# A change to a kernel

A Trainium2 kernel in raw Bass for eight cores. Each change is traced through the code before it is run; then its result is given, and at the end why.

## The inputs

From the reference program:

~~~python
kernel_name = 'mk_adaln_d1_jaxref_1024_7e81a6'
def setup_inputs(seed: int = 0):
    np.random.seed(seed)
    _w = jnp.asarray
    def _L0_attn_setup():
        import jax, jax.numpy as jnp
        import numpy as np
        K_HEADS = 16
        key = jax.random.key(seed)
        k1, k2 = jax.random.split(key)
        z = jax.random.normal(k1, (2, 2048, 1024), dtype=jnp.float32)
        W_qkv = jax.random.normal(k2, (3072, 1024), dtype=jnp.float32) * (1.0 / np.sqrt(1024))
        return {'z': z, 'W_qkv': W_qkv}
    _L0_attn_in = _L0_attn_setup()
    def _L0_ffn_setup():
        import jax, jax.numpy as jnp
        import numpy as np
        HIDDEN = 1024
        INNER = 4096
        def _weight_quant(w):
            scale = 1.0 / jnp.clip(jnp.mean(jnp.abs(w)), 1e-05)
            wq = jnp.clip(jnp.round(w * scale), -1.0, 1.0) / scale
            return w + jax.lax.stop_gradient(wq - w)
        def _act_quant(x):
            scale = 127.0 / jnp.clip(jnp.max(jnp.abs(x), axis=-1, keepdims=True), 1e-05)
            xq = jnp.clip(jnp.round(x * scale), -128.0, 127.0) / scale
            return x + jax.lax.stop_gradient(xq - x)
        def _bitlinear(x, w):
            return jnp.einsum('bsi,oi->bso', _act_quant(x), _weight_quant(w))
        key = jax.random.key(seed)
        k0, k1, k2, k3 = jax.random.split(key, 4)
        x = jax.random.normal(k0, (4, 2048, HIDDEN), dtype=jnp.float32)
        w_gate = jax.random.normal(k1, (INNER, HIDDEN), dtype=jnp.float32) / np.sqrt(HIDDEN)
        w_up = jax.random.normal(k2, (INNER, HIDDEN), dtype=jnp.float32) / np.sqrt(HIDDEN)
        w_down = jax.random.normal(k3, (HIDDEN, INNER), dtype=jnp.float32) / np.sqrt(INNER)
        return {'x': x, 'w_gate': w_gate, 'w_up': w_up, 'w_down': w_down}
    _L0_ffn_in = _L0_ffn_setup()
    _L0_c = _w((lambda *s: np.random.randn(*s).astype(np.float32) * 0.05)(8, 1024))
    _L0_wmod = _w((lambda *s: np.random.randn(*s).astype(np.float32) * 0.05)(1024, 6 * 1024) * (1024 ** -0.5))
    _d = {
        "L0_attn_z": _L0_attn_in["z"],
        "L0_attn_W_qkv": _L0_attn_in["W_qkv"],
        "L0_ffn_w_gate": _L0_ffn_in["w_gate"],
        "L0_ffn_w_up": _L0_ffn_in["w_up"],
        "L0_ffn_w_down": _L0_ffn_in["w_down"],
        "L0_c": _L0_c,
        "L0_wmod": _L0_wmod,
    }
    _x0 = _d["L0_attn_z"]
    _d["L0_attn_z"] = jax.random.normal(jax.random.fold_in(jax.random.key(seed), 1), (8, 2048, 1024), dtype=_x0.dtype)
    del _x0
    return _d
~~~

## The kernel

This version passes the check below. Parts that the changes do not touch are left out, as marked.

~~~python
import numpy as np
import concourse.bass as bass
import concourse.mybir as mybir
from collections import defaultdict, deque, namedtuple
from concourse.bass_utils import run_bass_kernel_spmd
# ... lines 6 to 11 stand in the diff
AX = mybir.AxisListType.X
D, T, NH, DH, NI = 1024, 2048, 16, 64, 4096
NP = NH // 2
NDB = D // 128
RND = 1.5 * 2.0 ** 23
EPS = 1e-5
ROOT = float(127 << 22)
TOP = 320.0
BANK_GAP = 4
NPT = 8
LAST = 32 * 16
# ... lines 23 to 25 left out
class Plan:
    def __init__(self):
        self.slots = []
        self.jobs = []
        self.jid = {}
        self.proj = defaultdict(list)
        self.av = defaultdict(list)
        self.rest = defaultdict(list)
        self.ln = defaultdict(list)
        self.qn = defaultdict(list)
        self.loads = defaultdict(list)
        self.parts = defaultdict(list)
        self.use = {}
        self.sqi = {}
# ... lines 40 to 46 stand in the diff
        return b, self.uses[b]
    def job(self, kind, a, b, c, n, cost, bank):
        j = len(self.jobs)
        self.jobs.append(Job(kind, a, b, c, n, cost, *self.bank(bank)))
        self.jid[(kind, a, b, c)] = j
        if kind == "qk":
            self.sqi[(a, b, c)] = len(self.sqi)
        return j
    def make(self):
        order = [("qk", 0, 1, 0), ("v", 0, 0, 0), ("v", 0, 1, 0),
                 ("qk", 0, 1, 1), ("nm", 0, 1, 0), ("v", 0, 2, 0), ("v", 0, 3, 0),
                 ("qk", 0, 1, 2), ("nm", 0, 1, 1), ("v", 0, 4, 0), ("v", 0, 5, 0),
                 ("qk", 0, 1, 3), ("nm", 0, 1, 2), ("v", 0, 6, 0), ("nm", 0, 1, 3),
                 ("qk", 0, 0, 0), ("v", 0, 7, 0), ("nm", 0, 0, 0)]
        size = {"qk": (8, 1.0), "nm": (1, 1.0), "v": (16, 0.5), "sc": (1, 0.5)}
        ends = [0.0] * 4
        for j, o in enumerate(order):
            self.job(*o, *size[o[0]], j % 4)
            ends[j % 4] = 1e-3 * j
            self.proj[("P", (0, 0, 0, 1, 1, 1, 1, 2, 2, 2, 2, 3, 3, 3, 3, 3, 3, 3)[j])].append(
                (j, 0, self.jobs[j].n))
# ... lines 68 to 74 stand in the diff
            st["due"] += n * cost
        def run(slot, budget):
            used = 0.0
            while used < budget:
                if st["cur"] is None:
                    if not queue:
                        return
                    if budget < 1e6 and st["now"] - min(ends[:2]) < BANK_GAP:
                        return
                    b = 1 if st["one"] or ends[1] < ends[0] else 0
                    st["cur"], st["at"] = self.job(*queue.popleft(), b), 0
                j = st["cur"]
                J = self.jobs[j]
                i0 = st["at"]
                while st["at"] < J.n and used < budget:
                    st["at"] += 1
                    used += J.cost
                    st["due"] -= J.cost
                self.proj[slot].append((j, i0, st["at"]))
                if st["at"] == J.n:
                    ends[J.bank] = st["now"] if budget < 1e6 else st["now"] + 1e-3 * st["ended"]
                    st["ended"] += 1
# ... lines 97 to 112 stand in the diff
        held = [False] * 4
        bgs = {"under": 0, "credit": 0, "ahead": 7, "n": 0}
        def part(slot, kind, m, k):
            if kind == "scale":
                put("sc", m, 0, 0, True)
                return True
# ... lines 119 to 128 stand in the diff
        def tick(slot, step, start):
# ... lines 130 to 136 stand in the diff
            if start:
                bgs["credit"] += 1
                bgs["ahead"] = start
            if bgs["credit"] and bg and bgs["under"] < 4 and not held[bgs["n"] % 4]:
                bgs["credit"] -= 1
                bgs["under"] += 1
                kind, m, k = bg.popleft()
                if kind in ("mean", "tern"):
                    b = bgs["n"] % 4
                    bgs["n"] += 1
                    held[b] = True
                    self.stg_uses[b] += 1
# ... lines 149 to 158 stand in the diff
                todo = [(c, 0, n) for n in ((1, 2), (3,), (), ())[q]]
            else:
                todo += [(c + 1, 1, n) for n in ((0,), (1,), (2, 3), ())[q]]
                todo += [(c + 1, 0, 0)] if q == 3 else []
            more = [((c + 1) // 2, 2 * q + u) for u in range(2)] if c % 2 and c + 1 < NP else []
            norm = None
            for t in todo:
                put("qk", *t)
                if norm:
                    put("nm", *norm)
                norm = t
# ... lines 170 to 176 left out
        side, qside, ready, x2 = deque(), deque(), set(), set()
        def ln_stage(slot):
# ... lines 179 to 181 left out
            if name == "scale3":
                ready.add(g)
            if name:
                self.ln[slot].append((g, name))
        def qn_stage(slot):
# ... lines 187 to 189 left out
            if name:
                self.qn[slot].append((g, name))
        def norm2(g, wide):
# ... lines 193 to 208 left out
            side.extend((g, names) for names in a)
# ... lines 210 to 214 left out
        def quant(g):
            qside.extend((g, n) for n in
                         ["comb", "", "maxT", "", "spread"] + ["q%d" % i for i in range(16)])
        avs = deque(range(LAST))
        step, began = 0, False
        while avs:
            s, slot = step, ("s", step)
            self.slots.append(slot)
            kt = s % 16
            if s < LAST:
# ... lines 225 to 228 left out
            while avs and (avs[0] // 16) * 16 + 5.5 + 0.76 * (avs[0] % 16) <= s and avs[0] <= s - 2:
                a = avs.popleft()
                self.av[slot].append(a)
                if a % 16 == 15:
                    rest.append(("divide", a // 16))
            if s < LAST:
                run(slot, st["due"] / max(1, 11 - kt))
            if rest:
                what, g = rest.popleft()
                self.rest[slot].append((what, g))
                if what == "divide":
                    rest.append(("add", g))
                else:
                    x2.add(g)
# ... lines 243 to 251 left out
            step += 1
        while rest:
            what, g = rest.popleft()
            self.rest[("end",)].append((what, g))
            if what == "divide":
                rest.append(("add", g))
# ... lines 258 to 260 left out
        def hook_a(slot, rate):
# ... lines 262 to 266 left out
            if bg or later:
                hooks[0] += 3
                bgs["credit"] += 1
                tick(slot, step + hooks[0], 4 if bg else None)
# ... lines 271 to 281 left out
        while bg or later:
# ... lines 283 to 302 left out
class View:
# ... lines 304 to 306 left out
    def wait_ge(self, sem, count):
        if self.seen.get(sem.name, 0) < count:
            self.eng.wait_ge(sem, count)
            self.seen[sem.name] = count
def build_nc():
    nc = bass.Bass("TRN2", target_bir_lowering=False)
    plan = Plan()
    def din(name, shape, dt=F32):
        return nc.dram_tensor(name, shape, dt, kind="ExternalInput").ap()
# ... lines 316 to 328 left out
    cst_d = din("cst", [128, 4])
    x2_d = nc.dram_tensor("x2d", [4 * NP * 128, 512], F32, kind="Internal").ap()
    td_d = nc.dram_tensor("td", [128, 32768], FP8, kind="Internal").ap()
    out_d = nc.dram_tensor("outT", [D, T], F32, kind="ExternalOutput").ap()
    base = -(-nc.sbuf_base // 32) * 32
    KB = 1024
    def at(name, kb, shape, dt):
        return nc.alloc_sbuf_tensor_at(name, shape, dt, offset=base + int(kb * KB))[:]
    ident = at("ident", 0, [128, 128], F32)
    onesf = at("ones_f", 0.5, [128, 128], F32)
    onesb = at("ones_b", 1, [128, 128], BF16)
    bswap = at("b_swap", 1.25, [128, 128], BF16)
    cst = at("cst_s", 1.5, [128, 4], F32)
    modv = at("modv", 1.53125, [128, 48], F32)
    avec = at("avec", 1.71875, [128, 8], F32)
    bvec = at("bvec", 1.75, [128, 8], F32)
    gav = at("gav", 1.78125, [128, 8], F32)
    gbv = at("gbv", 1.8125, [128, 8], F32)
    gtmp = at("gtmp", 1.84375, [128, 16], F32)
    bns = at("bns", 1.90625, [128, 4 * 12], F32)
# ... lines 349 to 354 stand in the diff
    sc1 = at("sc1", 2.625, [128, 8], F32)
    sc2 = at("sc2", 2.65625, [128, 8], F32)
    o = 3
    tg = at("tg", o, [128, 32768], FP8)
    tu = at("tu", o + 32, [128, 32768], FP8)
    xin = [at("xin%d" % i, (o, o, 145, 173)[i // 4] + 16 * (i // 4 == 1) + 4 * (i % 4),
              [128, 1024], F32) for i in range(16)]
    wm = [at("wm%d" % i, o + 32 + 4 * i if i < 6 else 67 + 4 * (i - 6) if i < 14 else
             (189, 199)[i - 14], [128, 1024], F32) for i in range(16)]
    cB = at("cB", o + 56, [128, 1024], F32)
    mjunk = at("mjunk", o + 60, [128, 1024], F32)
# ... lines 366 to 379 left out
    stg = [at("stg%d" % i, o + 4 * i, [128, 1024], F32) for i in range(4)]
# ... lines 381 to 386 left out
    tdo = [at("tdo%d" % i, o + 14 + i, [128, 1024], FP8) for i in range(2)]
# ... lines 388 to 432 left out
    sem = nc.alloc_semaphore
    d_const, d_const2, d_c = sem("d_const"), sem("d_const2"), sem("d_c")
    d_x = [sem("d_x%d" % i) for i in range(16)]
    d_wm = [sem("d_wm%d" % i) for i in range(16)]
    d_wqk = [sem("d_wqk%d" % i) for i in range(2)]
    d_wv = sem("d_wv")
    d_stg = [sem("d_stg%d" % i) for i in range(4)]
    d_td = [sem("d_td%d" % i) for i in range(2)]
    d_xr = [sem("d_xr%d" % i) for i in range(2)]
    d_x2 = [sem("d_x2_%d" % i) for i in range(2)]
    d_x2n = sem("d_x2n")
    d_dt = [sem("d_dt%d" % i) for i in range(4)]
    d_xo = [sem("d_xo%d" % i) for i in range(3)]
    d_out = [sem("d_out%d" % i) for i in range(3)]
    pe_turn, pe_proj, pe_score, pe_av = sem("pe_turn"), sem("pe_proj"), sem("pe_score"), sem("pe_av")
    pe_stat, pe_lnT, pe_lnS = sem("pe_stat"), sem("pe_lnT"), sem("pe_lnS")
    pe_gate, pe_up, pe_down = sem("pe_gate"), sem("pe_up"), sem("pe_down")
    pe_qT, pe_qS = sem("pe_qT"), sem("pe_qS")
    silu_c, x_sd, x_norm0, act_turn = sem("silu_c"), sem("x_sd"), sem("x_norm0"), sem("act_turn")
    act_sq, act_exp, act_cast, act_root = sem("act_sq"), sem("act_exp"), sem("act_cast"), sem("act_root")
    act_silu, act_abs, act_off, act_gq = sem("act_silu"), sem("act_abs"), sem("act_off"), sem("act_gq")
    own_v = sem("own_v")
    x_var, x_stat, turn_v, avec_done = sem("x_var"), sem("x_stat"), sem("turn_v"), sem("avec_done")
    mod_done, gav_done, gbv_done, vb_done = sem("mod_done"), sem("gav_done"), sem("gbv_done"), sem("vb_done")
    out = [sem("out%d" % i) for i in range(4)]
    km_done, div_done, x2_done = sem("km_done"), sem("div_done"), sem("x2_done")
    sum_done, scale_done = sem("sum_done"), sem("scale_done")
    ln_r, ln_max, lam_done, dg_done, hq_done = sem("ln_r"), sem("ln_max"), sem("lam_done"), sem("dg_done"), sem("hq_done")
    v_ty, v_gup, v_mab, v_comb, v_dg2, v_s2, v_vq, v_ot = (
# ... lines 462 to 469 stand in the diff
    def k_ready(c, n):
        J = jobs[jid[("qk", c, 1, n)]]
        return out[J.bank], J.use
    def v_ready(c, u):
        J = jobs[jid[("v", c // 2, u, 0)]]
        return out[J.bank], J.use
    def wm_slot(k):
        return k if k < 16 else k % 6
    def wm_count(k):
        return 16 * sum(wm_slot(i) == wm_slot(k) for i in range(k + 1))
# ... lines 480 to 482 left out
    def tensor_program():
        pe, te = View(nc.tensor), nc.tensor
        def turn(n):
            if n == 0:
                pe.wait_ge(x_norm0, 4)
            else:
                pe.wait_ge(x_normp, 4 * n)
            for db in range(8):
                b = db % 4
                if 8 * n + db >= 4:
                    p = 8 * n + db - 4
                    if p // 8 < 3 or p % 8 in ON_ACT[3]:
                        pe.wait_ge(act_turn, min(p, 24) + sum(i < p % 8 for i in ON_ACT[3]) * (p >= 24) + 1)
                    else:
                        pe.wait_ge(turn_v, sum(i not in ON_ACT[3] for i in range(p % 8)) + 1)
# ... lines 498 to 501 left out
                ins.then_inc(pe_turn, 1)
# ... lines 503 to 505 left out
        def proj(j, i0, i1):
            J = jobs[j]
# ... lines 508 to 518 left out
            elif J.kind == "nm":
# ... lines 520 to 523 left out
            elif J.kind == "v":
# ... lines 525 to 535 left out
            else:
                pe.wait_ge(sum_done, J.a + 1)
                take(J.bank, J.use)
                ins = te.matmul(bank[:, 0:1], onesf, mstat[:, 4 * J.a + 2:4 * J.a + 3],
# ... lines 540 to 542 left out
        def scores(s):
# ... lines 544 to 549 left out
            pe.wait_ge(q_done, 4 * c + q + 1)
# ... lines 551 to 570 left out
        def norm2(g, stage):
# ... lines 572 to 585 left out
            elif stage == "maxT":
# ... lines 587 to 592 left out
            elif stage == "spread":
# ... lines 594 to 599 left out
        def quant(g, stage):
# ... lines 601 to 607 left out
            elif stage == "spread":
# ... lines 609 to 614 left out
        def between(slot):
# ... lines 616 to 619 left out
            for piece in plan.proj[slot]:
                proj(*piece)
        def gate_up(g):
            pe.wait_ge(hq_done, g + 1)
            if g == 0:
                pe.wait_ge(act_exp, LAST)
            for i in range(16):
                b = i % 2
                if g == 0:
                    for m in range(2):
                        sb, use = plan.piece[("tern", m, 2 * i + 1)]
                        pe.wait_ge(stg_free[sb], use)
                if 16 * g + i >= 2:
                    pe.wait_ge(v_ty, 16 * g + i - 1)
                for o_ in range(2):
                    for db in range(8):
                        w = ((2 * i + o_) * 8 + db) * 128
                        ins = te.matmul(bankS(b)[:, o_ * 256:(o_ + 1) * 256], tg[:, w:w + 128],
# ... lines 638 to 642 left out
                for o_ in range(2):
                    for db in range(8):
                        w = ((2 * i + o_) * 8 + db) * 128
                        ins = te.matmul(bankS(2 + b)[:, o_ * 256:(o_ + 1) * 256], tu[:, w:w + 128],
# ... lines 647 to 679 left out
        for piece in plan.proj[("P", 0)]:
            proj(*piece)
# ... lines 682 to 685 left out
        for piece in plan.proj[("P", 1)]:
            proj(*piece)
        turn(3)
        pe.wait_ge(act_turn, 24)
        for piece in plan.proj[("P", 2)]:
            proj(*piece)
        pe.wait_ge(act_turn, 29)
        pe.wait_ge(turn_v, 3)
        for piece in plan.proj[("P", 3)]:
            proj(*piece)
        for slot in steps:
            s = slot[1]
            if s < LAST:
                for piece in plan.proj[("g", s)]:
                    proj(*piece)
# ... lines 701 to 703 left out
            for piece in plan.proj[slot]:
                proj(*piece)
# ... lines 706 to 722 left out
    def scalar_program():
        act, se = View(nc.scalar), nc.scalar
        def spread_out(x):
            var4 = bass.AP(bnm.tensor, 1, [[8, 128], [2, 4]])
            act.wait_ge(x_var, x + 1)
            se.activation(rstd[:, 12 * x:12 * x + 4], var4, AF.Sqrt,
                          bias=cst[:, 0:1]).then_inc(x_sd, 1)
        def turned(n):
            for db in ON_ACT[n]:
                act.wait_ge(pe_turn, 8 * n + db + 1)
                act.wait_ge(avec_done, 1)
                se.activation(hA[:, db * T + n * 512:db * T + (n + 1) * 512], bankS(db % 4),
                              AF.Identity, scale=avec[:, db:db + 1],
                              bias=modv[:, db:db + 1]).then_inc(act_turn, 1)
        def squares(j):
            J = jobs[j]
            if J.kind == "qk":
# ... lines 740 to 744 left out
                se.activation(sqn[sq % 2], bankP(J.bank), AF.Square).then_inc(act_sq, 1)
# ... lines 746 to 749 left out
        def norm2(g, stage):
            wide = g < 2
            j = int(stage[-1]) if stage[-1].isdigit() else 0
            if stage[:4] == "cast":
# ... lines 754 to 757 left out
                elif g:
                    act.wait_ge(lam_done, g)
                se.activation(lb[b], x2n[:, j * 512:(j + 1) * 512], AF.Copy)
                se.activation(lq[b], x2n[:, j * 512:(j + 1) * 512], AF.Square).then_inc(act_cast, 1)
            elif stage == "root":
                act.wait_ge(out[0], plan.use[("stat0", g)][1])
                se.activation(lvr, lvr, AF.Sqrt, bias=cst[:, 0:1]).then_inc(act_root, 1)
            elif stage[:6] == "affine" and not wide:
                act.wait_ge(cent, 4 * g + j + 1)
                act.wait_ge(vb_done, 1)
                for c in (2 * j, 2 * j + 1):
                    sl = x2n[:, c * 256:(c + 1) * 256]
                    ins = se.activation(sl, sl, AF.Identity, scale=bvec[:, c:c + 1],
                                        bias=modv[:, 24 + c:25 + c])
                ins.then_inc(aff, 1)
            elif stage[:4] == "size" and not wide:
# ... lines 774 to 778 left out
                se.activation(where[j], x2n[:, j * 512:(j + 1) * 512], AF.Abs).then_inc(siz, 1)
        def quant(g, stage):
            if stage[0] == "q":
                i = int(stage[1:])
                act.wait_ge(v_vq, 16 * g + i + 1)
                se.activation(vq[i % 2], vq[i % 2], AF.Identity, bias=cst[:, 1:2]).then_inc(act_off, 1)
                act.wait_ge(act_off, 16 * g + i + 1)
                se.activation(gq[g % 2][:, i * 1024:i * 1024 + 512], vq[i % 2], AF.Identity,
                              bias=cst[:, 2:3]).then_inc(act_gq, 1)
        def between(slot):
            for g, stage in plan.ln[slot]:
# ... lines 790 to 804 stand in the diff
                se.activation(sg[i % 3], gup[g % 2][:, i * 512:(i + 1) * 512],
                              AF.Abs).then_inc(act_abs, 1)
            for i in range(16):
                act.wait_ge(v_ty, 16 * g + i + 1)
                se.activation(sg[i % 3], sg[i % 3], AF.Silu).then_inc(act_silu, 1)
                if i:
                    size_of(i - 1)
                between(("A", g, i))
            size_of(15)
        se.dma_start(out=cst, in_=cst_d).then_inc(d_const, 16)
        se.dma_start(out=ident, in_=identf_d).then_inc(d_const, 16)
        act.wait_ge(d_const, 32)
        act.wait_ge(d_c, 16)
        se.activation(cB, cB, AF.Silu).then_inc(silu_c, 1)
        spread_out(0)
        act.wait_ge(x_stat, 1)
        for i in range(4):
            se.activation(xin[i], xin[i], AF.Identity, scale=rstd[:, 4 + i:5 + i],
                          bias=rstd[:, 8 + i:9 + i]).then_inc(x_norm0, 1)
# ... lines 824 to 834 left out
        for slot in steps:
            s = slot[1]
            if s < LAST:
# ... lines 838 to 841 left out
                se.activation(PT[s % NPT], psS[:, (s % 2) * 1024:(s % 2 + 1) * 1024], AF.Exp,
# ... lines 843 to 859 left out
    def vector_program():
        dve, ve = View(nc.vector), nc.vector
        own = [0]
        def then(ins):
            ins.then_inc(own_v, 1)
            own[0] += 1
        def wait_own():
            dve.wait_ge(own_v, own[0])
        def mod_dot(k):
            dve.wait_ge(d_wm[wm_slot(k)], wm_count(k))
            dve.wait_ge(silu_c, 1)
            dve.wait_ge(mod_done, k)
            ve.scalar_tensor_tensor(mjunk, wm[wm_slot(k)], 1.0, cB, ALU.mult, ALU.mult,
                                    accum_out=modv[:, k:k + 1]).then_inc(mod_done, 1)
        def gate_vec(dst, col, done):
            src = modv[:, col:col + 8]
            tq, uq = gtmp[:, 0:8], gtmp[:, 8:16]
            dve.wait_ge(mod_done, col + 8)
            ve.tensor_scalar(tq, src, 0.25, None, ALU.max)
            ve.tensor_scalar(uq, src, -0.25, None, ALU.min)
            then(ve.tensor_scalar(dst, src, 0.0, None, ALU.is_ge))
            wait_own()
            then(ve.tensor_sub(tq, tq, uq))
            wait_own()
            then(ve.tensor_mul(dst, dst, tq))
            wait_own()
            ve.tensor_add(dst, dst, uq).then_inc(done, 1)
        def stats(n):
            for i in range(4):
# ... lines 889 to 891 left out
                then(ve.bn_stats(bns[:, i * 12 + 6:i * 12 + 12], xs[:, 512:1024]))
# ... lines 893 to 901 left out
            then(ve.reciprocal(r[:, 4:8], r[:, 0:4]))
            wait_own()
            ve.scalar_tensor_tensor(r[:, 8:12], mu4, -1.0, r[:, 4:8], ALU.mult,
                                    ALU.mult).then_inc(x_stat, 1)
        def take_out(j):
            J = jobs[j]
            bank = bankP(J.bank)
            if J.kind == "qk":
                c, w, n = J.a, J.b, J.c
                if w:
                    dst = [Kz[c % 2][h][half(h), n * 512:(n + 1) * 512] for h in range(2)]
                    behind = (c - 2) * 64 + 63
                else:
                    dst = [Qz[(4 * c + n) % 3][h][half(h), :] for h in range(2)]
# ... lines 916 to 919 left out
                dve.wait_ge(fills, 8)
                ve.tensor_copy(dst[0], bank[half(0), :])
                ve.tensor_copy(dst[1], bank[half(1), :]).then_inc(out[J.bank], 1)
            elif J.kind == "nm":
                c, w, n = J.a, J.b, J.c
                dve.wait_ge(pe_proj, j + 1)
                dve.wait_ge(q_done, sum(jobs[i].kind == "nm" and not jobs[i].b for i in range(j)))
                if w:
                    ve.reduce_max(nkm[:, n:n + 1], bank, axis=AX).then_inc(out[J.bank], 1)
                    if n == 3:
                        dve.wait_ge(out[J.bank], J.use)
                        then(ve.reduce_max(nkm[:, 4:5], nkm[:, 0:4], axis=AX))
                        wait_own()
                        then(ve.tensor_scalar(nkm[:, 5:6].bitcast(I32), nkm[:, 4:5].bitcast(I32),
                                              0.5, ROOT, ALU.mult, ALU.add))
                        wait_own()
                        ve.tensor_scalar(nkm[:, 6 + c % 2:7 + c % 2], nkm[:, 5:6], -1.0, None,
                                         ALU.mult).then_inc(km_done, 1)
                else:
                    ve.tensor_scalar(yrt.bitcast(I32), bank.bitcast(I32), 0.5, ROOT,
                                     ALU.mult, ALU.add).then_inc(out[J.bank], 1)
            elif J.kind == "v":
                p, u = J.a, J.b
                dve.wait_ge(pe_proj, j + 1)
                dve.wait_ge(fills, 8)
                for i in range(2):
                    c = 2 * p + i
                    if c >= 3:
                        dve.wait_ge(pe_av, (c - 3) * 64 + 64)
                    dst = Vt[c % 3][:, u * 512:(u + 1) * 512].rearrange(
                        "p (k h e) -> p k h e", k=2, h=2)[:, :, :, 0:64]
                    src = bank.rearrange("p (k j h e) -> p k j h e", k=2, j=2, h=2)[:, :, i, :, :]
                    ins = ve.tensor_copy(dst, src)
                ins.then_inc(out[J.bank], 1)
            else:
                ms = mstat[:, 4 * J.a:4 * J.a + 4]
                dve.wait_ge(pe_proj, j + 1)
# ... lines 957 to 962 stand in the diff
                if i1 == jobs[j].n:
                    take_out(j)
        def finish(g):
            dve.wait_ge(pe_av, 16 * g + 16)
            then(ve.transpose(Dt[hi, :], psV[hi, :]))
            wait_own()
            then(ve.reciprocal(Dc[hi, :], Dt[hi, :].rearrange("p (j i) -> p j i", i=32)[:, :, 0]))
        def divide(g):
            wait_own()
            then(ve.transpose(Dt[hi, :].rearrange("p (j i) -> p j i", i=32),
                              Dc[hi, :].unsqueeze(2).broadcast_to([64, 32, 32])))
            wait_own()
            ve.tensor_tensor(Rt[lo, :], psA[lo, :], Dt[hi, 0:512], ALU.mult)
            ve.tensor_tensor(Rt[hi, :], psD[lo, :], Dt[hi, 512:1024],
                             ALU.mult).then_inc(div_done, 1)
        def add_residual(g):
# ... lines 979 to 983 left out
            ve.scalar_tensor_tensor(xr[b], Rt, gav[:, c:c + 1], xr[b], ALU.mult,
                                    ALU.add).then_inc(x2_done, 1)
        def norm2(g, stage):
# ... lines 987 to 990 left out
            if stage == "var":
                dve.wait_ge(pe_stat, 4 * g + 4)
                then(ve.tensor_scalar(lmu, bank[:, 0:256], 1.0 / D, None, ALU.mult))
                wait_own()
                then(ve.tensor_mul(lrs, lmu, lmu))
                wait_own()
                ve.scalar_tensor_tensor(lvr, bank[:, 256:512], 1.0 / D, lrs, ALU.mult,
                                        ALU.subtract).then_inc(out[0], 1)
            elif stage == "recip":
                dve.wait_ge(act_root, g + 1)
                then(ve.reciprocal(lrs, lvr))
                wait_own()
                ve.tensor_mul(lmu, lmu, lrs).then_inc(ln_r, 1)
            elif stage[:5] == "times" and g:
                dve.wait_ge(ln_r, g + 1)
                then(ve.tensor_tensor(xp, xp, bc3(lrs, 2), ALU.mult))
                times_at[j] = own[0]
            elif stage[:5] == "minus" and g:
                dve.wait_ge(own_v, times_at[j])
                ve.tensor_tensor(xp, xp, bc3(lmu, 2), ALU.subtract).then_inc(cent, 1)
            elif stage[:6] == "affine" and wide:
                dve.wait_ge(cent, 4 * g + j + 1)
                dve.wait_ge(vb_done, 1)
                for c in (2 * j, 2 * j + 1):
                    sl = x2n[:, c * 256:(c + 1) * 256]
                    ins = ve.tensor_scalar(sl, sl, bvec[:, c:c + 1], modv[:, 24 + c:25 + c],
                                           ALU.mult, ALU.add)
                ins.then_inc(aff, 1)
            elif stage[:4] == "size" and wide:
# ... lines 1020 to 1023 left out
                ve.scalar_tensor_tensor(where[j], h, -1.0, h, ALU.mult, ALU.max).then_inc(siz, 1)
            elif stage[:6] == "larger":
# ... lines 1026 to 1032 left out
            elif stage == "maxT":
# ... lines 1034 to 1038 left out
                then(ve.tensor_scalar(mm1, mm1, EPS, None, ALU.max))
                wait_own()
                then(ve.reciprocal(sc1[:, 0:2], mm1))
                wait_own()
                ve.tensor_scalar(sc1[:, 0:2], sc1[:, 0:2], 127.0, None, ALU.mult)
                dve.wait_ge(scale_done, 1)
                then(ve.tensor_scalar(sc1[:, 2:4], mm1, mstat[:, 0:1], 1.0 / 127.0,
                                      ALU.mult, ALU.mult))
                wait_own()
                dve.wait_ge(pe_lnS, g)
                for k in range(4):
                    ins = ve.tensor_scalar(dg1[:, k * 128:(k + 1) * 128], ident, sc1[:, k:k + 1],
                                           None, ALU.mult)
                ins.then_inc(dg_done, 1)
            elif stage == "spread":
                dve.wait_ge(pe_lnS, g + 1)
                then(ve.tensor_copy(alB[g % 2], bank[:, 256:512]))
                al_at[g] = own[0]
            elif stage[:5] == "scale":
                use = plan.use[("spread", g)][1]
                ins = ve.tensor_tensor(xp, xp, bc3(bank[:, 0:256], 2), ALU.mult)
# ... lines 1060 to 1062 left out
                else:
                    then(ins)
# ... lines 1065 to 1067 left out
                ins = ve.tensor_scalar(hq[g % 2][:, j * 512:(j + 1) * 512],
                                       x2n[:, j * 512:(j + 1) * 512], RND, RND, ALU.add,
# ... lines 1070 to 1073 left out
        def quant(g, stage):
# ... lines 1075 to 1079 left out
            elif stage == "maxT":
# ... lines 1081 to 1085 left out
                then(ve.tensor_scalar(m2, m2, EPS, None, ALU.max))
                wait_own()
                then(ve.reciprocal(s2, m2))
                wait_own()
                ve.tensor_scalar(s2, s2, 127.0, None, ALU.mult)
                then(ve.tensor_mul(gm, m2, m1[:, 2 * g:2 * g + 2]))
                wait_own()
                dve.wait_ge(scale_done, 3)
                then(ve.tensor_scalar(gm, gm, mstat[:, 4:5], mstat[:, 8:9], ALU.mult, ALU.mult))
                wait_own()
                then(ve.tensor_scalar(gm, gm, 1.0 / (127.0 * 127.0), None, ALU.mult))
                wait_own()
                dve.wait_ge(pe_qS, g)
                for k in range(4):
                    ins = ve.tensor_scalar(dg2[:, k * 128:(k + 1) * 128], ident,
                                           sc2[:, 2 + k:3 + k], None, ALU.mult)
                ins.then_inc(v_dg2, 1)
            elif stage == "spread":
# ... lines 1104 to 1106 left out
            elif stage:
# ... lines 1108 to 1111 left out
                ve.tensor_tensor(
                    vq[i % 2].rearrange("p (o t) -> p o t", o=2),
                    gup[g % 2][:, i * 512:(i + 1) * 512].rearrange("p (o t) -> p o t", o=2),
                    bc3(s2B, 2), ALU.mult).then_inc(v_vq, 1)
        def background(slot):
            for kind, m, k in plan.parts[slot]:
                if kind == "mean":
                    b, use = plan.piece[("mean", m, k)]
                    dve.wait_ge(d_stg[b], 16 * use)
                    ve.reduce_sum(macc[:, m * 32 + k:m * 32 + k + 1], stg[b], axis=AX,
                                  apply_absolute_value=True).then_inc(stg_free[b], 1)
                elif kind == "sum":
                    b, use = plan.piece[("mean", m, 31)]
                    dve.wait_ge(stg_free[b], use)
                    ve.reduce_sum(mstat[:, 4 * m + 2:4 * m + 3], macc[:, m * 32:(m + 1) * 32],
                                  axis=AX).then_inc(sum_done, 1)
                elif kind == "mod":
                    mod_dot(k)
# ... lines 1130 to 1144 stand in the diff
            for g, stage in plan.qn[slot]:
                quant(g, stage)
            if slot == ("A", 0, 0):
                gate_vec(gbv, 40, gbv_done)
            background(slot)
            taken_out(slot)
        def gate_up(g):
            gb = gup[g % 2]
            if g == 0:
                dve.wait_ge(d_x2[0], 16 * 16)
                dve.wait_ge(d_x2[1], 16 * 16)
            def product(i):
# ... lines 1157 to 1160 left out
                ve.tensor_tensor(gb[:, i * 512:(i + 1) * 512], sg[i % 3], bankS(2 + i % 2),
                                 ALU.mult).then_inc(v_gup, 1)
# ... lines 1163 to 1169 left out
            for i in range(16):
# ... lines 1171 to 1173 left out
                ve.tensor_tensor(
                    sg[i % 3].rearrange("p (o t) -> p o t", o=2),
                    bankS(i % 2).rearrange("p (o t) -> p o t", o=2), bc3(alB[g % 2], 2),
                    ALU.mult).then_inc(v_ty, 1)
# ... lines 1178 to 1185 left out
        def down(g):
            for dp in range(4):
# ... lines 1188 to 1194 left out
                if n >= 2:
                    dve.wait_ge(xo_done, n - 1)
                for k in range(2):
                    d = 2 * dp + k
                    ins = ve.scalar_tensor_tensor(
                        ot[dp % 2][:, k * 256:(k + 1) * 256], bank[:, k * 256:(k + 1) * 256],
                        gbv[:, d:d + 1], gmB[g % 2], ALU.mult, ALU.mult)
# ... lines 1202 to 1205 left out
        dve.wait_ge(mod_done, 16)
        ve.tensor_scalar(avec, modv[:, 8:16], 1.0, None, ALU.add).then_inc(avec_done, 1)
# ... lines 1208 to 1212 left out
        for db in range(8):
            if db not in ON_ACT[3]:
                dve.wait_ge(pe_turn, 24 + db + 1)
                dve.wait_ge(avec_done, 1)
                ve.tensor_scalar(hA[:, db * T + 1536:db * T + 2048], bankS(db % 4),
                                 avec[:, db:db + 1], modv[:, db:db + 1], ALU.mult,
                                 ALU.add).then_inc(turn_v, 1)
# ... lines 1220 to 1226 left out
        for slot in steps:
            s = slot[1]
            if s < LAST:
# ... lines 1230 to 1234 left out
            for what, g in plan.rest[slot]:
                (divide if what == "divide" else add_residual)(g)
# ... lines 1237 to 1239 left out
        for what, g in plan.rest[("end",)]:
            (divide if what == "divide" else add_residual)(g)
# ... lines 1242 to 1244 left out
        between(("pre", 1))
        gate_up(1)
        for i in range(plan.extra):
            between(("A", 1, 16 + i))
        for g in range(1, 8):
            between(("preC", g))
            down(g - 1)
            if g < 7:
                between(("pre", g + 1))
                gate_up(g + 1)
        between(("preC", 8))
# ... lines 1256 to 1262 stand in the diff
            ge.dma_start(out=wqk[c % 2], in_=wqk_d[c * 128:(c + 1) * 128, :]).then_inc(d_wqk[c % 2], 16)
        def load_wv(p):
            if p:
                pool.wait_ge(pe_proj, jid[("v", p - 1, 7, 0)] + 1)
            ge.dma_start(out=wv, in_=wv_d[p * 128:(p + 1) * 128, :]).then_inc(d_wv, 16)
        def shift_rows(slot):
            for j, i0, i1 in plan.proj[slot]:
                J = jobs[j]
                if J.kind == "nm" and not J.b and i1 == J.n:
                    c, n = J.a, J.c
                    col = nkm[:, 6 + c % 2:7 + c % 2]
# ... lines 1274 to 1281 stand in the diff
                    pool.wait_ge(own_g, rows["own"])
                    ge.tensor_scalar(qz[1][0:1, :], yrt[0:1, :], col[0:1, :], TOP,
                                     ALU.mult, ALU.add).then_inc(q_done, 1)
                    rows["q"] += 1
        def norm2(g, stage):
            j = int(stage[-1]) if stage[-1].isdigit() else 0
            xp = x3[:, 2 * j:2 * j + 2, :]
            if g == 0 and stage[:5] == "times":
                pool.wait_ge(ln_r, 1)
                ge.tensor_tensor(xp, xp, bc3(lrs, 2), ALU.mult).then_inc(own_g, 1)
                rows["own"] += 1
            elif g == 0 and stage[:5] == "minus":
                pool.wait_ge(own_g, rows["own"])
                ge.tensor_tensor(xp, xp, bc3(lmu, 2), ALU.subtract).then_inc(cent, 1)
        def background(slot):
            for kind, m, k in plan.parts[slot]:
                if kind == "p1":
                    b, use = plan.piece[("tern", m, k)]
# ... lines 1300 to 1312 stand in the diff
            background(slot)
            shift_rows(slot)
        def add_out(g):
            for dp in range(4):
                n = 4 * g + dp
                pool.wait_ge(v_ot, n + 1)
                pool.wait_ge(d_xo[n % 3], 16 * (n // 3 + 1))
                ge.tensor_tensor(xo[n % 3], xo[n % 3], ot[dp % 2], ALU.add).then_inc(xo_done, 1)
        for i in range(3):
            ge.memset(Vt[i], 1.0)
        for i in range(3):
            for h in range(2):
                ge.memset(Qz[i][h], 0.0)
        for i in range(2):
            for h in range(2):
                ge.memset(Kz[i][h], 0.0).then_inc(fills, 1)
                pool.wait_ge(fills, 4 * i + 2 * h + 1)
                row = 64 * (1 - h)
                ge.memset(Kz[i][h][row:row + 1, :], 1.0).then_inc(fills, 1)
                pool.wait_ge(fills, 4 * i + 2 * h + 2)
# ... lines 1333 to 1335 left out
        for n in range(1, 4):
# ... lines 1337 to 1339 left out
            for i in range(4):
                xs = xin[n * 4 + i]
                ge.tensor_scalar(xs, xs, rstd[:, 12 * n + 4 + i:12 * n + 5 + i],
                                 rstd[:, 12 * n + 8 + i:12 * n + 9 + i], ALU.mult,
                                 ALU.add).then_inc(x_normp, 1)
        shift_rows(("P", 3))
        for slot in steps:
            s = slot[1]
            if s < LAST and s % 16 == 0:
# ... lines 1349 to 1368 left out
    def sync_program():
# ... lines 1370 to 1372 left out
        def mod_load(k):
            b = wm_slot(k)
            sp.wait_ge(mod_done, wm_before(k))
# ... lines 1376 to 1390 left out
        def norm2(g, stage):
            if stage == "load":
                q, off = g // 2, (g % 2) * 256
                last = 28 + q
                sp.wait_ge(d_x2[last % 2], 16 * (last // 2 + 1))
                if g:
                    sp.wait_ge(hq_done, g)
                sp.wait_ge(pe_proj, jid[("qk", 7, 0, 3)] + 1)
                src = bass.AP(x2_d.tensor, q * NP * 128 * 512 + off,
                              [[512, 128], [128 * 512, NP], [1, 256]])
# ... lines 1401 to 1407 stand in the diff
                                 in_=tdo[k % 2]).then_inc(d_td[k % 2], 16)
            for kind, m, k in plan.loads[slot]:
                if kind == "mod":
                    mod_load(k)
                else:
                    b, use = plan.piece[(kind, m, k)]
                    sp.wait_ge(pe_turn, 32)
                    if use > 1:
                        sp.wait_ge(stg_free[b], use - 1)
                    src = (wg_d, wu_d, wd_d)[m]
                    sy.dma_start(out=stg[b], in_=src[:, k * 1024:(k + 1) * 1024]).then_inc(d_stg[b], 16)
# ... lines 1419 to 1422 left out
        def down_loads(n):
            g, dp = n // 4, n % 4
            for k in range(2):
# ... lines 1426 to 1429 left out
                if n == 0:
                    for i in range(4):
                        sp.wait_ge(stg_free[i], plan.stg_uses[i])
                if g == 0:
                    for i in range(2):
                        sp.wait_ge(d_td[i], 16 * (2 * d + 2))
# ... lines 1436 to 1442 left out
        def store(n):
            g, dp = n // 4, n % 4
            sp.wait_ge(xo_done, n + 1)
            dst = bass.AP(out_d.tensor, 2 * dp * 128 * T + g * 256, [[T, 128], [128 * T, 2], [1, 256]])
            sy.dma_start(out=dst, in_=xo[n % 3].rearrange("p (k t) -> p k t",
                                                         k=2)).then_inc(d_out[n % 3], 16)
        def down(g):
            for dp in range(4):
# ... lines 1451 to 1453 left out
                if n:
                    store(n - 1)
# ... lines 1456 to 1464 left out
        for dst, src in ((onesb, onesb_d), (bswap, bswap_d), (onesf, onesf_d)):
            sy.dma_start(out=dst, in_=src).then_inc(d_const2, 16)
# ... lines 1467 to 1475 left out
        for slot in steps:
            for what, g in plan.rest[slot]:
                if what == "add":
                    store_x2(g)
            between(slot)
        for what, g in plan.rest[("end",)]:
            if what == "add":
# ... lines 1483 to 1498 left out
        store(31)
# ... lines 1500 to 1509 left out
def kernel(L0_attn_z, L0_attn_W_qkv, L0_ffn_w_gate, L0_ffn_w_up, L0_ffn_w_down,
# ... lines 1511 to 1528 left out
    shared = {
# ... lines 1530 to 1533 left out
        "cst": np.tile(np.array([[EPS, RND, -RND, 0.0]], f32), (128, 1)),
# ... lines 1535 to 1539 left out
    for b in range(B):
# ... lines 1541 to 1544 left out
        in_maps.append(m)
# ... lines 1546 to 1548 left out
~~~

## The check

Each version is built for the chip and then run in the instruction-level simulator with its race detector on. The run must end, and the outputs must be finite and agree with the reference within bounds. A version can fail by a data race, a semaphore race, a deadlock, NaN or inf, wrong values, a read of memory that it has not written, or a refusal by the build. The simulator fills memory that was never written with NaN and refuses most reads of bytes that still belong to an earlier tile.

## Change 1, to the kernel above

~~~diff
--- before.py
+++ after.py
@@ -6,6 +6,7 @@
 F32 = mybir.dt.float32
 BF16 = mybir.dt.bfloat16
 I32 = mybir.dt.int32
+I8 = mybir.dt.int8
 FP8 = mybir.dt.float8e4
 AF = mybir.ActivationFunctionType
 ALU = mybir.AluOpType
@@ -40,7 +41,6 @@
         self.uses = [0] * 4
         self.piece = {}
         self.stg_uses = [0] * 4
-        self.p1i = {}
         self.make()
     def bank(self, b):
         self.uses[b] += 1
@@ -68,7 +68,7 @@
         ended = len(order)
         queue, st = deque(), {"cur": None, "at": 0, "due": 0.0, "ended": ended, "one": False,
                               "now": 0}
-        scaled, meaned = set(), set()
+        scaled, placed = set(), set()
         def put(kind, a, b, c, first=False):
             n, cost = size[kind]
             (queue.appendleft if first else queue.append)((kind, a, b, c, n, cost))
@@ -97,16 +97,13 @@
                     st["cur"] = None
                     if J.kind == "sc":
                         scaled.add(J.a)
-        bg = deque()
-        for m in range(2):
-            bg.extend(("mean", m, k) for k in range(32))
+        bg = deque(("mean", 0, k) for k in range(32))
         bg.append(("sum", 0, 0))
         bg.extend(("mod", 0, k) for k in range(24, 48))
-        bg.append(("sum", 1, 0))
         for m in range(2):
-            bg.extend(("tern", m, k) for k in range(32))
-        bg.extend(("mean", 2, k) for k in range(32))
-        bg.append(("sum", 2, 0))
+            for k in range(32):
+                bg.extend((("mean", m + 1, k), ("tern", m, k)))
+            bg.append(("sum", m + 1, 0))
         bg.extend(("tern", 2, k) for k in range(32))
         later = deque()
         rest, rest_end = deque(), [-9]
@@ -119,10 +116,10 @@
             if kind == "p1":
                 if m not in scaled:
                     return False
-                self.p1i[(m, k)] = len(self.p1i)
-            if kind == "p2" and (m, k) not in self.p1i:
+            if kind == "store" and ("p1", m, k) not in placed:
                 return False
-            if kind in ("mean", "p2"):
+            placed.add((kind, m, k))
+            if kind in ("mean", "p1"):
                 held[self.piece[("mean" if kind == "mean" else "tern", m, k)][0]] = False
             self.parts[slot].append((kind, m, k))
             return True
@@ -130,7 +127,7 @@
             quiet = not rest and step > rest_end[0] + 1
             for _ in range(len(later)):
                 when, what, last = later.popleft()
-                if when <= step and quiet and part(slot, *what):
+                if when <= step and (quiet or what[0] in ("p1", "store")) and part(slot, *what):
                     bgs["under"] -= last
                 else:
                     later.append((when, what, last))
@@ -149,10 +146,11 @@
                     self.piece[(kind, m, k)] = (b, self.stg_uses[b])
                 if kind != "sum":
                     self.loads[slot].append((kind, m, k))
-                ps = {"mean": ["mean"], "tern": ["p1", "p2"], "mod": ["mod"],
+                ps = {"mean": ["mean"], "tern": ["p1", "store"][:1 + (m == 2)], "mod": ["mod"],
                       "sum": ["sum", "scale"] if m != 1 else ["sum", "vb", "scale"]}[kind]
                 for i, p in enumerate(ps):
-                    later.append((step + bgs["ahead"] + 3 * i, (p, m, k), i == len(ps) - 1))
+                    later.append((step + bgs["ahead"] + 3 * i, (p, m, k),
+                                  i == (0 if kind == "tern" else len(ps) - 1)))
         def queue_group(c, q):
             todo = [(c, 0, q + 1)] if q < 3 else []
             if c + 1 == NP:
@@ -349,6 +347,7 @@
     bnm = at("bnm", 2.09375, [128, 8], F32)
     rstd = at("rstd", 2.6875, [128, 48], F32)
     macc = at("macc", 206, [128, 96], F32)
+    tint = at("tint", 206.5, [128, 1024], I8)
     mstat = at("mstat", 2.34375, [128, 12], F32)
     nkm = at("nkm", 2.40625, [128, 16], F32)
     m1 = at("m1", 2.5625, [128, 16], F32)
@@ -462,8 +461,7 @@
         sem("v_ty"), sem("v_gup"), sem("v_mab"), sem("v_comb"), sem("v_dg2"), sem("v_s2"),
         sem("v_vq"), sem("v_ot"))
     own_g = sem("own_g")
-    fills, x_normp, q_done, p1_done, xo_done = (
-        sem("fills"), sem("x_normp"), sem("q_done"), sem("p1_done"), sem("xo_done"))
+    fills, x_normp, q_done, xo_done = sem("fills"), sem("x_normp"), sem("q_done"), sem("xo_done")
     cent, aff, siz = sem("cent"), sem("aff"), sem("siz")
     stg_free = [sem("stg_free%d" % i) for i in range(4)]
     jobs, jid = plan.jobs, plan.jid
@@ -790,15 +788,6 @@
                 norm2(g, stage)
             for g, stage in plan.qn[slot]:
                 quant(g, stage)
-            for kind, m, k in plan.parts[slot]:
-                if kind == "p2" and (slot[0] != "s" or slot[1] >= LAST):
-                    b, use = plan.piece[("tern", m, k)]
-                    if m == 2 and k >= 2:
-                        act.wait_ge(d_td[k % 2], 16 * (k // 2))
-                    act.wait_ge(p1_done, plan.p1i[(m, k)] + 1)
-                    dst = tdo[k % 2] if m == 2 else (tg, tu)[m][:, k * 1024:(k + 1) * 1024]
-                    se.activation(dst, stg[b], AF.Identity, bias=cst[:, 2:3],
-                                  saturate=False).then_inc(stg_free[b], 1)
         def gate_up(g):
             def size_of(i):
                 act.wait_ge(v_gup, 16 * g + i + 1)
@@ -957,6 +946,8 @@
                 ve.tensor_scalar(ms[:, 0:1], bank[:, 0:1], 1.0 / (NI * D), 1e-5, ALU.mult,
                                  ALU.max).then_inc(out[J.bank], 1)
                 dve.wait_ge(out[J.bank], J.use)
+                then(ve.tensor_scalar(ms[:, 3:4], ms[:, 0:1], -1.0, None, ALU.mult))
+                wait_own()
                 ve.reciprocal(ms[:, 1:2], ms[:, 0:1]).then_inc(scale_done, 1)
         def taken_out(slot):
             for j, i0, i1 in plan.proj[slot]:
@@ -1130,15 +1121,6 @@
                 elif kind == "vb":
                     dve.wait_ge(mod_done, 40)
                     ve.tensor_scalar(bvec, modv[:, 32:40], 1.0, None, ALU.add).then_inc(vb_done, 1)
-                elif kind == "p2" and slot[0] == "s" and slot[1] < LAST:
-                    b, use = plan.piece[("tern", m, k)]
-                    if m == 2 and k >= 2:
-                        dve.wait_ge(d_td[k % 2], 16 * (k // 2))
-                    dve.wait_ge(p1_done, plan.p1i[(m, k)] + 1)
-                    dve.wait_ge(pe_turn, 32)
-                    dst = tdo[k % 2] if m == 2 else (tg, tu)[m][:, k * 1024:(k + 1) * 1024]
-                    ve.tensor_scalar(dst, stg[b], -RND, None, ALU.add,
-                                     saturate=False).then_inc(stg_free[b], 1)
         def between(slot):
             for g, stage in plan.ln[slot]:
                 norm2(g, stage)
@@ -1256,7 +1238,8 @@
         down(7)
     def gpsimd_program():
         pool, ge = View(nc.gpsimd), nc.gpsimd
-        rows = {"tern": 0, "own": 0, "q": 0}
+        freed = [None]
+        rows = {"own": 0, "q": 0}
         def load_wqk(c):
             if c >= 2:
                 pool.wait_ge(pe_proj, jid[("qk", c - 2, 0, 3)] + 1)
@@ -1274,8 +1257,9 @@
                     qz = Qz[(4 * c + n) % 3]
                     pool.wait_ge(out[J.bank], J.use)
                     pool.wait_ge(km_done, c + 1)
-                    pool.wait_ge(p1_done, rows["tern"])
                     pool.wait_ge(q_done, rows["q"])
+                    if freed[0]:
+                        pool.wait_ge(stg_free[freed[0][0]], freed[0][1])
                     ge.tensor_scalar(qz[0][64:65, :], yrt[64:65, :], col[64:65, :], TOP,
                                      ALU.mult, ALU.add).then_inc(own_g, 1)
                     rows["own"] += 1
@@ -1300,13 +1284,25 @@
                     pool.wait_ge(d_stg[b], 16 * use)
                     pool.wait_ge(scale_done, m + 1)
                     pool.wait_ge(q_done, rows["q"])
-                    ge.tensor_scalar(stg[b], stg[b], mstat[:, 4 * m + 1:4 * m + 2], RND,
-                                     ALU.mult, ALU.add).then_inc(own_g, 1)
+                    ge.tensor_scalar(stg[b], stg[b], mstat[:, 4 * m:4 * m + 1],
+                                     mstat[:, 4 * m + 3:4 * m + 4], ALU.min,
+                                     ALU.max).then_inc(own_g, 1)
                     rows["own"] += 1
                     pool.wait_ge(own_g, rows["own"])
-                    ge.tensor_scalar(stg[b], stg[b], RND + 1.0, RND - 1.0, ALU.min,
-                                     ALU.max).then_inc(p1_done, 1)
-                    rows["tern"] += 1
+                    if freed[0]:
+                        pool.wait_ge(stg_free[freed[0][0]], freed[0][1])
+                    ge.tensor_scalar(tint, stg[b], mstat[:, 4 * m + 1:4 * m + 2], 1.0, ALU.mult,
+                                     ALU.mult).then_inc(own_g, 1)
+                    rows["own"] += 1
+                    if m == 2 and k >= 2:
+                        pool.wait_ge(d_td[k % 2], 16 * (k // 2))
+                    pool.wait_ge(pe_turn, 32)
+                    if m == 1:
+                        pool.wait_ge(mod_done, 48)
+                    pool.wait_ge(own_g, rows["own"])
+                    dst = tdo[k % 2] if m == 2 else (tg, tu)[m][:, k * 1024:(k + 1) * 1024]
+                    ge.tensor_copy(dst, tint, saturate=False).then_inc(stg_free[b], 1)
+                    freed[0] = (b, use)
         def between(slot):
             for g, stage in plan.ln[slot]:
                 norm2(g, stage)
@@ -1401,7 +1397,7 @@
                 sy.dma_start(out=x3, in_=src).then_inc(d_x2n, 16)
         def background(slot):
             for kind, m, k in plan.parts[slot]:
-                if kind == "p2" and m == 2:
+                if kind == "store":
                     b, use = plan.piece[("tern", m, k)]
                     sp.wait_ge(stg_free[b], use)
                     sy.dma_start(out=td_d[:, k * 1024:(k + 1) * 1024],
~~~

### Trace

1. The hunks, in the diff's order.
 - A dtype name `I8` is added and `p1i` is removed.
 - `scaled, meaned` becomes `scaled, placed`.
 - `bg` is reordered: mean 0, sum 0, mods 24..47, then for m = 0, 1 the pairs (mean m+1, tern m) followed by sum m+1, and tern 2 last.
 - `part` now gates "store" on a placed p1 and releases `held` at "p1".
 - `tick` lets p1 and store run when not `quiet`. A tern now has parts p1 and, for m = 2, store; `under` falls at p1.
 - `tint` [128,1024] I8 is added at 206.5 KB.
 - `p1_done` is removed.
 - The ACT and DVE p2 blocks are removed.
 - DVE adds a write of `mstat` column 4m+3.
 - Pool: `shift_rows` waits on `stg_free` through `freed`. The p1 body becomes clamp, multiply into int8, and copy to fp8 with `stg_free`.
 - Sync keys its td store on "store".

2. Arithmetic. Old: w·(1/s) + RND, clamp to RND±1, subtract RND. New: `mstat[:, 4*m:4*m+1]` (s) as `ALU.min`, column 4m+3 (−s) as `ALU.max`, then times column 4m+1 (1/s), written to int8. For w = 0.3s the product is 0.3, giving 0. For w = 0.7s it is 0.7, giving 1 if the conversion rounds to nearest. For w = 5s the clamp gives s, and s·(1/s) is 1 within an ulp, giving 1. The product inside the clamp is the same fp32 product as before, so ties fall alike. If the conversion truncated, 0.7 would become 0 and the result would be wrong. The Trainium skill does not say how a Pool write of fp32 to int8 rounds. This stays the main numeric doubt. The values −1, 0 and 1 are exact in fp8.

3. Who writes column 4m+3? `mstat` is [128,12], so columns 3, 7 and 11 exist. The printed users touch 4m (mean), 4m+1 (reciprocal) and 4m+2 (sum). DVE waits on `out[J.bank]`, writes −s with `then`, runs `wait_own()`, and then issues the reciprocal with `scale_done`. Pool's `pool.wait_ge(scale_done, m + 1)` therefore covers the new column. Closed.

4. Operands. All four Pool operands (stg, mstat, tint, tg/tu/tdo) lie in SBUF, so the rule against PSUM on Pool is kept. Pointer scalars are [128,1] fp32. Whether `tensor_copy` takes `saturate` is not shown; the removed calls passed it to `tensor_scalar` and `activation`.

5. Space. `macc` is 384 bytes at 206 KB and ends at 206.375; `tint` runs from 206.5 to 207.5 KB plus `base`. The SBUF page gives about 208 KiB usable. `base` and the hidden allocations are not printed, so neither the margin nor an overlap can be formed. 512 bytes remain for `base` if the limit is 208 KiB measured from zero.

6. Pool chain for one piece, say tern (0,0). Load wait on `d_stg`, clamp in place with `own_g`, wait `own_g`, no `freed` yet, multiply to `tint` with `own_g`, wait, copy to tg with `stg_free`. For (0,1), `pool.wait_ge(stg_free[freed[0][0]], freed[0][1])` comes before the next write to `tint`, so the previous copy's read is complete. The skill's GPSIMD page warns that consecutive Pool instructions are not a barrier between cores; each dependent pair here has a semaphore wait. Is stg[b] reused early? Its last reader is the multiply, whose `own_g` is waited on before the copy that frees it. Closed.

7. Semaphore `stg_free[b]` is incremented by DVE (mean) and Pool (tern). Load number `use` waits for `use - 1`, so increment number `use` cannot precede the earlier one. A `freed` wait may be passed by a later increment, which itself follows the awaited one. No ambiguous count.

8. Overwritten regions. tg lies over the xin tiles; `pool.wait_ge(pe_turn, 32)` covers their readers. tu lies over wm slots 0..5, `cB` and `mjunk`; `if m == 1: pool.wait_ge(mod_done, 48)` means all 48 dots are done. This wait was not needed in that form before, and it is present where Pool now writes. tdo: for k = 2 the wait is `d_td[0] >= 16`, store 0; for k = 31 it is `d_td[1] >= 240`, 15 stores. Correct.

9. Removed waits. `shift_rows` used `p1_done` to order Pool behind p1; the `freed` wait replaces it, and the copy is the last p1 instruction. ACT's p2 also freed the buffers; Pool now does. PE's gate_up waits on piece 2i+1 only, and needs 2i as well: piece 2i+1 waits on 2i's copy through `freed` when p1 order follows k. Closed for in-order placement.

10. Sum after mean. Sum 0 now follows mean (0,31) directly. It waits on `stg_free` for piece 31; earlier means ran before it on DVE. sum 2 directly followed mean 2 before as well. All of these are quiet-gated in order, so the sequence on DVE is kept. `vb` waits on `mod_done` 40, and the mods precede sum 1 in `bg`.

11. Can the store order lock? p1 (2,k) waits for store k−2. A store is due 3 steps after its p1. If pieces k−2 and k start fewer than 3 steps apart, p1 k could lie in an earlier slot than store k−2. A load placed in that slot for the freed buffer would then make sync wait on p1 k before reaching the store. In `hook_a` the step grows by 3 per tick and one piece starts per tick, so k−2 and k are at least 6 apart. When p1s pile up behind `scaled`, `later` keeps the order p1 0, store 0, p1 1, store 1, and sync issues a slot's stores before its loads. In the attention steps the cadence of `tick` stands in left-out lines, so the case there cannot be settled.

12. Does tern 1 come too late? 32 mean-2 pieces now run ahead of the end of tern 1. If they reached the ("A",0,i) slots, DVE's mean in slot i would follow PE's product i, while PE waits for tern (1,2i+1). That would need a lag large enough to starve sync's buffers. Against this, `under` now falls at p1 and p1 ignores `quiet`, so pieces retire sooner. The count of steps per credit is left out; no cycle is shown.

13. Weighing. Every printed dependency of the Pool chain carries a wait, and the new buffer and column are written before they are read. The open points are the int8 rounding (wrong values), schedule cycles in steps 11 and 12 (deadlock), and space at 206.5 KB. None is demonstrated. The riskiest new access is Pool's write of tu over wm, `cB` and `mjunk`, closed by `pool.wait_ge(mod_done, 48)`. The forecast is a pass, with moderate confidence.

Verdict before the run: it passes the check (chance of passing: 66 in 100).

### Result

The version deadlocked.

~~~text
DeadlockException: Deadlock detected!
simulate(): machine quiescent with 5 timeline(s) still parked — deadlock:
  Core 0: PL waits for SP, SP waits for PL.
  Core 0: PL is stuck at I-18510 (EventSemaphore, just before kernel.py:1304): d_td0 (Sem142) is 32 and must be >= 48. SP I-19386 (DMACopy, kernel.py:1403) would add 16, but comes 2 instructions after I-19384, where SP is stuck; 13 more instructions would add to it.
  Core 0: SP is stuck at I-19384 (EventSemaphore, just before kernel.py:1414): stg_free2 (Sem224) is 41 and must be >= 42. PL I-18512 (TensorCopy, kernel.py:1304) would add 1, but comes 2 instructions after I-18510, where PL is stuck; 6 more instructions would add to it.
  Core 0: ACT is stuck at I-13010 (EventSemaphore, just before kernel.py:831): pe_score (Sem161) is 511 and must be >= 512. PE I-4309 (Matmult, kernel.py:550) would add 1, but comes 5 instructions after I-4304, where PE is stuck.
  Core 0: DVE is stuck at I-15656 (EventSemaphore, just before kernel.py:1007): cent (Sem219) is 0 and must be >= 1. PL I-18556 (TensorTensor, kernel.py:1279) would add 1, but comes 46 instructions after I-18510, where PL is stuck; 31 more instructions would add to it.
  Core 0: PE is stuck at I-4304 (EventSemaphore, just before kernel.py:588): lam_done (Sem203) is 0 and must be >= 1. DVE I-15686 (TensorTensor, kernel.py:1023) would add 1, but comes 30 instructions after I-15656, where DVE is stuck; 7 more instructions would add to it.
~~~

## Trying a fix

Step 11 found it, for piece (2,6). PL's `d_td0` >= 48 counts the stores of pieces 0, 2 and 4. SP reaches store 4 only after the load that needs `stg_free2` >= 42, which the copy of piece 6 adds. `part` must place store k−2 before `p1` k.

~~~diff
--- before.py
+++ after.py
@@ -115,5 +115,5 @@
                 return True
             if kind == "p1":
-                if m not in scaled:
+                if m not in scaled or m == 2 and k >= 2 and ("store", m, k - 2) not in placed:
                     return False
             if kind == "store" and ("p1", m, k) not in placed:
~~~

A buffer is now released by `p1` k only after store k−2 has its slot, and sync issues a slot's stores before its loads, so the cycle closes. Stores need neither `quiet` nor a free `under`, so the planner still advances. Pieces of m = 0 and 1 keep their slots up to this point. Open are the left-out end slots, a later cycle between engines, and the int8 rounding, which the deadlock hid from the output comparison. Chance of passing: 69 in 100.

The patched version passed the check.

The run confirms that planning store k−2 before `p1` k removes the deadlock, and the int8 outputs agree within the check's bounds; the patched version was not run on a chip. The patch cures the fault: it breaks the cycle of waits. It gives up some freedom: a `p1` of m = 2, and the release of its buffer, may be planned later. Planning each store in its p1's slot, as it once stood in p2's, is another place to mend, not run.

## Why change 1 failed

The rule: where an instruction that frees a buffer waits for a store, the queue that issues the store must not first wait for that buffer. It comes from the waits of both programs, which each queue meets in order. Before the change, `held` fell at "p2" and the store went into that same slot, where sync issues stores ahead of loads. A chip would hang too.

The trace in hindsight. Step 11 named the cycle, then left it open: "at least 6 apart", and for the attention steps "cannot be settled". Step 13 then forecast a pass. The 6 rests on `hooks[0] += 3`, so it speaks for `hook_a` alone. The message puts the hang before the last score, so in the attention steps. There pieces k−2 and k likely start closer together, though the exact slots need the left-out lines.

The printed code offered a firmer test. "store" is due `3 * i` steps on, yet `under` falls at `i == (0 if kind == "tern" ...)` and `held` at `("mean", "p1")`. From that slot a new load is allowed, and nothing ties it to the earlier store. That gap deserved more weight than a default pass.

Step 11's remark that sync issues a slot's stores before its loads covers a store and a load of one slot, not a load in an earlier slot. Nor does the order in `later` rule the case out: `tick` passes over a store that is not yet due and may still place the p1 behind it. The patched version relies on the order within a slot, once the store's slot is no later than the p1's. Step 12's separate cycle through tern 1 was not shown by the runs, and the doubt about int8 rounding in step 2 did not come true in the simulator.

To carry over. When a change releases a buffer at an earlier planned part, and the releasing instruction itself waits for a store, check that the in-order queue still issues that store (here store k−2) before any load that waits on that release.
